# A change to a kernel

A Trainium2 kernel in raw Bass for eight cores. Each change is traced through the code before it is run; then its result is given, and at the end why.

## The inputs

From the reference program:

~~~python
kernel_name = 'mk_flamingo_gated_d2_seqx_r4_c56b54'
~~~

The reference program's inputs, by name, type and shape, before any split over the cores:

~~~text
x: float32 [16, 112, 256]
ctx_768: float32 [16, 375, 192]
mask_BxS2_bk0: bool [16, 375]
g_xattn: float32 [2]
g_ffn: float32 [2]
L0_xattn_ln_x_g: float32 [192]
L0_xattn_ln_x_b: float32 [192]
L0_xattn_ln_l_g: float32 [256]
L0_xattn_ln_l_b: float32 [256]
L0_xattn_qn_g: float32 [64]
L0_xattn_kn_g: float32 [64]
L0_xattn_Wq: float32 [256, 256]
L0_xattn_Wkv: float32 [512, 192]
L0_xattn_Wlkv: float32 [512, 256]
L0_xattn_Wo: float32 [256, 256]
L0_xattn_bo: float32 [256]
L0_ffn_gate_query: float32 [16, 256]
L0_ffn_log_temp: float32 []
L0_ffn_w1: float32 [16, 256, 1024]
L0_ffn_b1: float32 [16, 1024]
L0_ffn_w2: float32 [16, 1024, 256]
L0_ffn_b2: float32 [16, 256]
L1_xattn_Wq: float32 [256, 256]
L1_xattn_bq: float32 [256]
L1_xattn_Wk: float32 [192, 256]
L1_xattn_bk: float32 [256]
L1_xattn_Wv: float32 [192, 256]
L1_xattn_bv: float32 [256]
L1_xattn_Wo: float32 [256, 256]
L1_xattn_bo: float32 [256]
L1_ffn_attn_norm_w: float32 [256]
L1_ffn_ffn_norm_w: float32 [256]
L1_ffn_wq: float32 [256, 256]
L1_ffn_wk: float32 [256, 256]
L1_ffn_wv: float32 [256, 256]
L1_ffn_wo: float32 [256, 256]
L1_ffn_router_w: float32 [256, 8]
L1_ffn_w1: float32 [8, 256, 512]
L1_ffn_w3: float32 [8, 256, 512]
L1_ffn_w2: float32 [8, 512, 256]
L1_ffn_freqs_cis: float32 [512, 16]
~~~

## The kernel

This version passes the check below. Parts that the changes do not touch are left out, as marked.

~~~python
from contextlib import ExitStack
import concourse.bass as bass
from concourse import mybir
F32 = mybir.dt.float32
F16 = mybir.dt.float16
U8 = mybir.dt.uint8
ALU = mybir.AluOpType
ACT = mybir.ActivationFunctionType
AX = mybir.AxisListType
CORES = 8
B_ALL = 16
B = B_ALL // CORES
S, D = 112, 256
C, CD = 375, 192
CT, CP = 3, 125
CF = CD // 2
DC = D // 128
H0, HD0 = 4, 64
KEYS0 = C + S
# ... lines 20 to 22 left out
E0, F0, CAP = 16, 1024, 64
# ... lines 24 to 32 left out
M_PIECES = {"xa1": range(0, 3), "sa": range(3, 3 * 4), "ex1": range(3 * 4, 3 * E1)}
LN_EPS = 1e-5
RMS_EPS = 1e-6
RMS_MIN_SQ = 1e-16
NEG = -1e9
MASKED = 1e30
COLS, ROWS = {}, {}
# ... lines 40 to 50 stand in the diff
    shape[axis] = n
    return ap.broadcast_to(shape)
class Chain:
    def __init__(self, eng, sem, base=0):
        self.eng, self.sem, self.base, self.n = eng, sem, base, 0
    def __call__(self, instruction):
        self.n += 1
        instruction.then_inc(self.sem, 1)
        self.eng.wait_ge(self.sem, self.base + self.n)
class Core:
    def __init__(self, nc, inputs, out):
        self.nc, self.inp, self.out = nc, inputs, out
# ... lines 63 to 71 left out
    def row(self, name, c=0, n=None, parts=S):
        at, width = ROWS[name]
        return self.rows[0:parts, at + c:at + c + (width - c if n is None else n)]
class Stage:
    def __init__(self, core, name):
        self.core, self.nc, self.name, self.stack = core, core.nc, name, ExitStack()
# ... lines 78 to 85 left out
        return self.stack.enter_context(self.nc.psum_tensor(f"{self.name}_{name}", [128, cols], dt))
    def sem(self, name):
        self.core.spent.append(self.nc.alloc_semaphore(name=f"{self.name}_{name}"))
        return self.core.spent[-1]
def after(eng, sem, value):
    if not (isinstance(value, int) and value <= 0):
        eng.wait_ge(sem, value)
# ... lines 93 to 121 stand in the diff
    banks = {("cT", b, j): f"score{j}" for b in range(B) for j in range(2)}
    banks.update({("xT", b, 0): f"ptb{b}" for b in range(B)})
    banks.update({("kT", 0, j): f"ptb{j}" for j in range(2)})
    banks.update({("qT", b, 0): f"outb{b}" for b in range(B)})
    banks.update({("pv", b, j): f"outb{b}" for b in range(B) for j in range(H0)})
    banks.update({("sc", b, j): f"score{j % 2}" for b in range(B) for j in range(H0)})
    banks.update({("pt", b, j): f"ptb{j % 2}" for b in range(B) for j in range(H0)})
# ... lines 129 to 132 left out
def xa0_at(what, b, j=0):
    return nth(XA0_PE, what, b, j)
def l0_xattn_stage(core):
    nc, inp = core.nc, core.inp
    def keep(name, shape, dt=F32):
        return core.stack.enter_context(nc.sbuf_tensor(name, shape, dt))
    core.stored = core.stack.enter_context(nc.semaphore("stored"))
    core.x = keep("x_tokens", [S, B, D])
    core.x_sums = keep("x_sums", [S, B, 6])
    core.ident = keep("ident", [128, 128])
    core.cols = keep("cols", [128, NCOLS])
    core.rows = keep("rows", [128, NROWS])
    core.half = keep("minus_half", [128, 64])
    core.identh = keep("ident_half", [128, 128], F16)
    core.gate_query = keep("gate_query", [128, DC, B, B * E0])
    core.gate = keep("gate_tanh", [128, 4])
    core.w_staged = core.w0_stack.enter_context(nc.sbuf_tensor("w0_staged", [128, STAGES, W0], F32))
    core.w_first = core.w0_stack.enter_context(nc.sbuf_tensor("w0_first", [128, RING, 2, W0], F16))
    core.w_second = core.w0_stack.enter_context(nc.sbuf_tensor("w0_second", [128, RING, W0], F32))
    with Stage(core, "xa0") as st:
# ... lines 153 to 155 left out
        xmom, xve, xrstd, xve2 = st.sb("xmom", [S, B, 2]), st.sb("xve", [S, B]), st.sb("xrstd", [S, B]), st.sb("xve2", [S, B])
        wkv = st.sb("wkv", [CF, 2, 2 * D])
        wl = st.sb("wl", [128, DC, 3 * D])
        wo = st.sb("wo", [128, DC, D])
        masks = st.sb("masks", [S, B, C], U8)
        maskadd = st.sb("maskadd", [S, B, KEYS0])
        bo = st.sb("bo", [S, D])
        gains = st.sb("gains", [S, HD0])
        cn = ctx
        xn = st.sb("xn", [S, B, D])
        cT = st.sb("cT", [CF, B, 2, C])
        xT = st.sb("xT", [128, B, DC, S])
        kv = st.sb("kv", [CP, B, CT, 2 * D])
        lat = st.sb("lat", [S, B, 3 * D])
        unit_k = st.sb("unit_k", [CP, B, CT, D])
        unit_kq = st.sb("unit_kq", [S, B, 2 * D])
        ssc, rrc = st.sb("ssc", [CP, B, CT * H0]), st.sb("rrc", [CP, B, CT * H0])
        ssl, rrl = st.sb("ssl", [S, B, 2 * H0]), st.sb("rrl", [S, B, 2 * H0])
        kc16, kl16 = st.sb("kc16", [CP, B, CT, H0, 2 * HD0], F16), st.sb("kl16", [S, B, H0, 2 * HD0], F16)
        q16, qlow = st.sb("q16", [S, B, H0, 2 * HD0], F16), st.sb("qlow", [S, B, H0, HD0], F16)
        kT = st.sb("kT", [128, B, H0, KEYS0], F16)
        qT, qlowT = st.sb("qT", [128, B, H0 * S], F16), st.sb("qlowT", [HD0, B, H0 * S], F16)
        scores = st.sb("scores", [S, 3, KEYS0])
# ... lines 179 to 182 left out
        diag = st.sb("diag", [S, 2, S])
        add = ctx[0:S, 0, :, :].rearrange("p t d -> p (t d)")[:, 0:D]
        headsT = st.sb("headsT", [128, B, DC, S])
        banks = {name: st.bank(name) for name in dict.fromkeys(XA0_BANKS.values())}
        (x_in, rows_in, cols_in, ident_in, wkv_in, wl_in, wo_in, mask_in, gate_ready, half_ready, stats, var_ready,
         rstd_ready, const, zeroed, cn_ready, cT_written, cT_ready, xn_ready, xT_written, xT_ready, kv_written, lat_written,
# ... lines 189 to 201 stand in the diff
        core.high = {engine: st.sem(f"high_{engine}") for engine in ("act", "dve")}
        core.low = st.sem("low")
        kT_ready = (kT_act, kT_dve)
        pT_ready = {"act": pT_act, "dve": pT_dve}
        at = xa0_at
        def bank_of(*event):
            return banks[XA0_BANKS[event]]
        def kT_bank(b, j):
            return bank_of("kT", b, j)[:].bitcast(F16)[:, 0:2 * (CT * (CP + 1) + S)].rearrange("p (h s) -> p h s", h=2)
        def kT_parts(b, j):
            to, of = kT[:, b, 2 * j:2 * j + 2, :], kT_bank(b, j)
            tiles = CT * (CP + 1)
            return ((to[:, :, 0:C].rearrange("p h (t s) -> p h t s", t=CT),
                     of[:, :, 0:tiles].rearrange("p h (t s) -> p h t s", t=CT)[:, :, :, 0:CP]),
                    (to[:, :, C:KEYS0], of[:, :, tiles:tiles + S]))
# ... lines 217 to 221 left out
        def per_head(a):
            return a.rearrange("p (h d) -> p h d", d=HD0)
        with nc.Block() as block:
            @block.sync
            def _(sp):
                def context(b):
                    sp.dma_start(ctx[:, b, :, :], inp["ctx"][b, :, :].rearrange("(t p) d -> p t d", p=CP))\
                      .then_inc(ctx_in[b], 16)
# ... lines 230 to 241 stand in the diff
                    sp.dma_start(core.gate_query[:, :, b, b * E0:(b + 1) * E0],
                                 inp["gate_query"].rearrange("(c p) n -> p c n", p=128)).then_inc(gate_query_in, 16)
                for e in range(1, STAGES):
                    load_first(core, sp, e)
                for e in range(RING):
                    load_second(core, sp, e)
                sp.wait_ge(gate_query_in, 16 * B)
            @block.gpsimd
            def _(pool):
                pool.memset(core.half[:], -0.5).then_inc(half_ready, 1)
                pool.wait_ge(half_ready, 1)
# ... lines 253 to 261 stand in the diff
                power(crstd[:, 1, :], cve[:, 1, :], CP, CT)
                for j in EARLY:
                    split_low(core, pool, j)
            @block.vector
            def _(dve):
                def moments(n, out, sums_of, xs):
                    for k, x in enumerate(xs):
# ... lines 269 to 275 left out
                dve.memset(core.gate_query[:], 0.0).then_inc(zeroed, 1)
                steps = 0
                for what, b, j in XA0_DVE:
                    if what == "moments":
                        dve.wait_ge(ctx_in[b], 16)
                        moments(steps, lambda t: cmom[:, b, t, :], lambda t: csums[:, b, t, :],
                                [ctx[:, b, t, :] for t in range(CT)])
# ... lines 283 to 289 stand in the diff
                    if what == "x" and j == 0:
                        dve.wait_ge(x_in, 16)
                        moments(steps, lambda n: xmom[:, n, :], lambda n: core.x_sums[:, n, :],
                                [core.x[:, n, :] for n in range(B)])
# ... lines 294 to 300 stand in the diff
                            dve.wait_ge(stats, steps)
                        dve.tensor_scalar(xve2[:], xve2[:], LN_EPS, None, ALU.add).then_inc(var_ready, 1)
                    if what == "identh":
                        dve.wait_ge(ident_in, 16)
                        dve.tensor_copy(core.identh[:], core.ident[:]).then_inc(const, 1)
                    if what == "xn":
                        if b == 0:
                            dve.wait_ge(rstd_ready, 3)
                            dve.tensor_tensor(xrstd[:], xrstd[:], xve2[:], ALU.mult).then_inc(stats, 1)
                            steps += 1
# ... lines 311 to 323 stand in the diff
                        sq, per = unit_k[:, b, j, :], ssc[:, b, j * H0:(j + 1) * H0]
                        dve.wait_ge(kv_ready, at("kv", b, j))
                        dve.tensor_tensor(sq, kv[:, b, j, 0:D], kv[:, b, j, 0:D], ALU.mult).then_inc(sqc_ready, 1)
                        dve.wait_ge(sqc_ready, CT * b + j + 1)
                        dve.tensor_reduce(per, sq.rearrange("p (h d) -> p h d", h=H0), AX.X, ALU.add).then_inc(ssc_ready, 1)
                        if j == CT - 1:
                            dve.wait_ge(ssc_ready, (CT + 1) * b + CT)
                            dve.tensor_scalar(ssc[:, b, :], ssc[:, b, :], 1.0 / HD0, RMS_MIN_SQ, ALU.mult, ALU.max)\
                               .then_inc(ssc_ready, 1)
                    if what == "ssl":
                        kq = lat[:, b, 0:2 * D]
                        dve.wait_ge(lat_ready, at("lat", b, 0))
                        dve.tensor_tensor(unit_kq[:, b, :], kq, kq, ALU.mult).then_inc(sql_ready, 1)
                        dve.wait_ge(sql_ready, b + 1)
                        dve.tensor_reduce(ssl[:, b, :], unit_kq[:, b, :].rearrange("p (h d) -> p h d", h=2 * H0), AX.X,
                                          ALU.add).then_inc(ssl_ready, 1)
                        dve.wait_ge(ssl_ready, 2 * b + 1)
                        dve.tensor_scalar(ssl[:, b, :], ssl[:, b, :], 1.0 / HD0, RMS_MIN_SQ, ALU.mult, ALU.max)\
                           .then_inc(ssl_ready, 1)
                    if what == "unc":
                        dve.wait_ge(rrc_ready, b + 1)
                        dve.tensor_tensor(unit_pair(b, j),
                                          kv[:, b, :, 0:D].rearrange("p t (h d) -> p t h d", h=H0)[:, :, 2 * j:2 * j + 2, :],
                                          widen(rrc[:, b, :].rearrange("p (t h) -> p t h", h=H0)[:, :, 2 * j:2 * j + 2], 3, HD0),
                                          ALU.mult).then_inc(unitc_ready, 1)
                    if what == "unl":
                        l3 = per_head(unit_kq[:, b, :])
                        dve.wait_ge(rrl_ready, b + 1)
                        dve.tensor_tensor(l3, per_head(lat[:, b, 0:2 * D]), widen(rrl[:, b, :], 2, HD0), ALU.mult)\
                           .then_inc(unitl_ready, 1)
                        dve.wait_ge(unitl_ready, 2 * b + 1)
                        dve.wait_ge(const, 2)
                        dve.tensor_tensor(l3[:, H0:2 * H0, :], l3[:, H0:2 * H0, :], widen(gains[:], 1, H0), ALU.mult)\
                           .then_inc(unitl_ready, 1)
                    if what == "lol":
                        l3 = per_head(unit_kq[:, b, :])
                        dve.wait_ge(highl, 2 * b + 1)
                        dve.tensor_tensor(kl16[:, b, :, HD0:2 * HD0], l3[:, 0:H0, :], kl16[:, b, :, 0:HD0], ALU.subtract)\
# ... lines 362 to 364 left out
                        dve.tensor_tensor(qlow[:, b, :, :], l3[:, H0:2 * H0, :], q16[:, b, :, 0:HD0], ALU.subtract)\
                           .then_inc(lowl, 1)
                    if what == "loc":
                        pair = kc16[:, b, :, 2 * j:2 * j + 2, :]
                        dve.wait_ge(highc, 2 * b + j + 1)
                        dve.tensor_tensor(pair[:, :, :, HD0:2 * HD0], unit_pair(b, j), pair[:, :, :, 0:HD0], ALU.subtract)\
                           .then_inc(lowc, 1)
                    if what == "kT" and j == 1:
                        dve.wait_ge(kT_written, at("kT", b, j))
                        for to, of in kT_parts(b, j):
                            dve.tensor_copy(to, of).then_inc(kT_dve, 1)
                    if what == "sc":
# ... lines 377 to 383 stand in the diff
                                                 op1=ALU.min, accum_out=top[:, b, j:j + 1]).then_inc(scores_ready, 1)
                    if what == "diag":
                        i = at("sc", b, j)
                        dve.wait_ge(probs_ready, i)
                        dve.reciprocal(rtotal[:, b, j:j + 1], total[:, b, j:j + 1]).then_inc(rtotal_ready, 1)
                        dve.wait_ge(rtotal_ready, i)
                        after(dve, pt_written, i - 2)
                        dve.tensor_scalar(diag[:, i % 2, :], core.ident[0:S, 0:S], rtotal[:, b, j:j + 1], None, ALU.mult)\
                           .then_inc(diag_ready, 1)
                    if what == "pt" and XA0_PT_BY[j] == "dve":
                        i = at("pt", b, j)
                        dve.wait_ge(pt_written, i)
# ... lines 396 to 401 stand in the diff
                        dve.wait_ge(x_updated, 2 * at("wo", b) - 1)
                        dve.tensor_tensor(core.x[:, b, :], core.x[:, b, :], add, ALU.add).then_inc(x_updated, 1)
                        dve.wait_ge(x_updated, 2 * at("wo", b))
                        dve.bn_stats(core.x_sums[:, b, :], core.x[:, b, :])
            @block.scalar
            def _(act):
                act.dma_start(core.x[:], inp["x"].rearrange("b s d -> s b d")).then_inc(x_in, 16)
                act.dma_start(core.rows[:, 0:4], inp["rows"][:, 0:4].broadcast_to([128, 4])).then_inc(gates_in, 16)
                act.dma_start(core.cols[:], inp["cols"]).then_inc(cols_in, 16)
                act.preload_act_table_set("exp_and_others")
                act.wait_ge(gates_in, 16)
                act.activation(core.gate[:], core.rows[:, 0:4], ACT.Tanh).then_inc(gate_ready, 1)
                act.preload_act_table_set("natural_log_exp_and_others")
                act.wait_ge(cols_in, 16)
                for what, b, j in XA0_ACT:
                    if what == "split":
                        split_high(core, act, EARLY[j])
                    if what == "cT":
                        act.wait_ge(cT_written, at("cT", b, j))
                        act.activation(cT[:, b, j, :], bank_of("cT", b, j)[0:CF, 0:C], ACT.Identity,
                                       scale=core.col("lnx_g", j, parts=CF),
                                       bias=core.col("lnx_b", j, parts=CF)).then_inc(cT_ready, 1)
                    if what == "xT":
                        act.wait_ge(xT_written, at("xT", b))
# ... lines 426 to 428 left out
                    if what == "kv":
                        act.wait_ge(kv_written, at("kv", b, j))
                        act.activation(kv[:, b, j, :], bank_of("kv", b, j)[0:CP, :], ACT.Copy).then_inc(kv_ready, 1)
                    if what == "lat":
                        of = (slice(0, 2 * D), slice(2 * D, 3 * D))[j]
                        act.wait_ge(lat_written, at("lat", b, j))
                        act.activation(lat[:, b, of], bank_of("lat", b, j)[0:S, 0:of.stop - of.start], ACT.Copy)\
                           .then_inc(lat_ready, 1)
                    if what in ("rrc", "rrl"):
# ... lines 438 to 441 left out
                        act.wait_ge(rr_step, [e for e in XA0_ACT if e[0] in ("rrc", "rrl")].index((what, b, j)) + 1)
                        act.activation(rr[:, b, :], rr[:, b, :], ACT.Exp, scale=-0.5).then_inc(ready, 1)
                    if what == "hil":
                        l3 = per_head(unit_kq[:, b, :])
                        act.wait_ge(unitl_ready, 2 * b + 1)
                        act.activation(kl16[:, b, :, 0:HD0], l3[:, 0:H0, :], ACT.Copy).then_inc(highl, 1)
# ... lines 448 to 450 left out
                    if what == "hic":
                        act.wait_ge(unitc_ready, 2 * b + j + 1)
                        act.activation(kc16[:, b, :, 2 * j:2 * j + 2, 0:HD0], unit_pair(b, j), ACT.Copy).then_inc(highc, 1)
                    if what == "kT" and j == 0:
                        act.wait_ge(kT_written, at("kT", b, j))
                        for to, of in kT_parts(b, j):
                            act.activation(to, of, ACT.Copy).then_inc(kT_act, 1)
                    if what == "qT":
                        act.wait_ge(qT_written, at("qT", b))
                        both = bank_of("qT", b, 0)[:].bitcast(F16)
                        act.activation(qT[:, b, :], both[:, 0:H0 * S], ACT.Copy).then_inc(qT_ready, 1)
                        act.activation(qlowT[:, b, :], both[0:HD0, H0 * S:2 * H0 * S], ACT.Copy).then_inc(qT_ready, 1)
# ... lines 463 to 467 left out
                    if what == "pt" and XA0_PT_BY[j] == "act":
# ... lines 469 to 471 left out
                        act.activation(pT[:, i % 2, :], bank_of("pt", b, j)[0:CP, 0:4 * S], ACT.Copy).then_inc(pT_act, 1)
                    if what == "hT":
                        act.wait_ge(pv_written, at("pv", b, H0 - 1))
                        act.activation(headsT[:, b, :, :].rearrange("p c s -> p (c s)"), bank_of("pv", b, 0)[:, 0:DC * S],
                                       ACT.Copy).then_inc(hT_ready, 1)
            @block.tensor
            def _(pe):
                idc, ids = core.ident[0:CP, 0:CP], core.ident[0:S, 0:S]
                pe.wait_ge(ident_in, 16)
                def wait_read(what, b, j):
# ... lines 482 to 485 left out
                    elif what == "pv":
                        pe.wait_ge(hT_ready, b + 1)
# ... lines 488 to 492 left out
                for what, b, j in XA0_PE:
# ... lines 494 to 507 left out
                    if what == "kv":
                        pe.wait_ge(cT_ready, at("cT", b, 1))
# ... lines 510 to 515 left out
                    if what == "lat":
                        pe.wait_ge(xT_ready, DC * at("xT", b))
# ... lines 518 to 524 left out
                    if what == "kT":
                        pe.wait_ge(lowc, 2 * b + j + 1)
                        pe.wait_ge(lowl, 2 * b + 1)
                        pe.wait_ge(const, 1)
# ... lines 529 to 542 left out
                    if what == "sc":
# ... lines 544 to 548 left out
                        pe.matmul(o, qlowT[:, b, of], kT[0:HD0, b, j, :], start=False, stop=True).then_inc(sc_written, 1)
# ... lines 550 to 557 left out
                    if what == "pv":
                        i = at("pt", b, j)
                        pe.wait_ge(*pT_made(b, j))
                        pe.wait_ge(lat_ready, at("lat", b, 1))
                        pe.wait_ge(kv_ready, at("kv", b, CT - 1))
# ... lines 563 to 568 left out
                    if what == "wo":
                        pe.wait_ge(hT_ready, b + 1)
# ... lines 571 to 574 left out
                        last.then_inc(wo_written, 1)
def load_first(core, sp, e):
    if e >= STAGES:
        wait_split(core, sp, e - STAGES)
    sp.dma_start(core.w_staged[:, e % STAGES, :].rearrange("p (c f) -> p c f", f=F0),
                 core.inp["w1"][e, :, :].rearrange("(c p) f -> p c f", p=128)).then_inc(core.first_in[e % STAGES], 16)
def load_second(core, sp, e, used=None):
    if e >= RING:
        sp.wait_ge(used, e - RING + 1)
    sp.dma_start(core.w_second[:, e % RING, :].rearrange("p (c f) -> p c f", f=D),
                 core.inp["w2"][e, :, :].rearrange("(c p) f -> p c f", p=128)).then_inc(core.second_in[e % RING], 16)
def wait_split(core, eng, e):
    eng.wait_ge(core.low, (e + 1) * PIECES)
def split_high(core, eng, j, used=None):
# ... lines 589 to 593 left out
    to, staged = core.w_first[:, e % RING, 0, at], core.w_staged[:, e % STAGES, at]
# ... lines 595 to 615 left out
class ContextPrep:
    def __init__(self, core, st):
# ... lines 618 to 620 left out
        self.core, self.inp = core, core.inp
        core.k1, core.k2 = (keep(n, [128, B, H1 // HG, C], F16) for n in ("k1", "k2"))
        core.v = keep("v", [CP, B, CT, H1, 2 * VW], F16)
        core.xa1_wq, core.xa1_wo = (keep(n, [128, DC, D]) for n in ("xa1_wq", "xa1_wo"))
# ... lines 625 to 627 left out
        self.cT = st.sb("cT", [CF, B, 2, 2, C], F16)
        self.khi, self.klow = (st.sb(n, [128, 3, C], F16) for n in ("khi", "klow"))
        self.banks = [st.bank(f"front{n}") for n in range(FRONT_BANKS)]
        (self.wkv_in, self.ctx_in, self.rest_in, self.whi_ready, self.wlo_ready, self.ones_ready, self.cT_written, self.cT_hi,
         self.cT_lo, self.k_written, self.khi_ready, self.klow_ready, self.k2_ready, self.k1_ready, self.v_written, self.v_hi,
         self.v_lo) = (st.sem(n) for n in
# ... lines 634 to 639 left out
    def load(self, sp):
        sp.dma_start(self.wkv[:], self.inp["w1kv"].rearrange("(c p) n -> p c n", p=CF)).then_inc(self.wkv_in, 16)
# ... lines 642 to 644 left out
        for dst, src in ((self.core.xa1_wq, "w1q"), (self.core.xa1_wo, "w1o")):
            sp.dma_start(dst[:], self.inp[src].rearrange("(c p) n -> p c n", p=128)).then_inc(self.rest_in, 16)
    def pe(self, pe, event):
        what, b, j = event
        n = CTX_EVENTS.index(event)
        if n >= FRONT_BANKS:
            of = CTX_EVENTS[n - FRONT_BANKS]
            pe.wait_ge({"cT": self.cT_lo, "k": self.k1_ready, "v": self.v_lo}[of[0]], self.at(*of))
# ... lines 653 to 659 left out
        if what == "k":
            pe.wait_ge(self.cT_lo, self.at("cT", b, 1))
# ... lines 662 to 671 left out
    def act(self, act, event):
        what, b, j = event
        n, bank = self.at(*event), self.bank(event)
        if what == "cT":
            act.wait_ge(self.cT_written, n)
            act.activation(self.cT[:, b, j, 0, :], bank[0:CF, 0:C], ACT.Copy).then_inc(self.cT_hi, 1)
# ... lines 678 to 687 left out
        what, b, j = event
# ... lines 689 to 698 left out
        what, b, j = event
# ... lines 700 to 712 left out
def routing_stage(core, keep):
    nc, inp = core.nc, core.inp
    BE = B * E0
    BLK = 32
    PADDED = 4 * BLK
    core.norm_hi = keep("norm_hi", [S, B, D], F16)
    core.norm_lo = keep("norm_lo", [S, B, D], F16)
    core.place = keep("place", [S, BE])
    core.gates = keep("gates", [S, BE])
    core.b1 = keep("b1", [128, E0, F0 // 128])
    core.b2 = keep("b2", [128, E0, D])
    with Stage(core, "route") as st:
        core.biases_in = st.sem("biases_in")
        prep = ContextPrep(core, st)
        moments, ve, rstd = st.sb("moments", [S, B, 2]), st.sb("ve", [S, B]), st.sb("rstd", [S, B])
        xn = st.sb("xn", [S, B, D])
        xT = st.sb("xT", [128, B, DC * S])
        invt = st.sb("invt", [BE, 1])
        rows = st.sb("rows", [BE, PADDED])
# ... lines 732 to 744 left out
        (dve_step, normed, hi_ready, xT_written, xT_ready, logits_written, t_ready, u_ready,
         e_ready, s_ready, l_ready, v_ready, ul_ready, aff_ready, place_written, tscale, var_ready, rstd_ready) = (
            st.sem(n) for n in "dve_step normed hi_ready xT_written xT_ready logits_written t_ready u_ready "
            "e_ready s_ready l_ready v_ready ul_ready aff_ready place_written tscale var_ready rstd_ready".split())
        with nc.Block() as block:
            @block.sync
            def _(sp):
                prep.load(sp)
                sp.dma_start(core.b1[:].rearrange("p e f -> p (e f)"), inp["b1"]).then_inc(core.biases_in, 16)
# ... lines 754 to 759 left out
            def _(pool):
                pool.wait_ge(var_ready, 1)
                pool.tensor_tensor(rstd[:], ve[:], core.half[0:S, 0:B], ALU.pow).then_inc(rstd_ready, 1)
# ... lines 763 to 772 left out
            def _(dve):
# ... lines 774 to 777 left out
                dve.tensor_scalar(ve[:], moments[:, :, 1], LN_EPS, None, ALU.add).then_inc(var_ready, 1)
                dve.memset(rows[:], 0.0)
                dve.memset(ones[:], 1.0)
                dve.wait_ge(rstd_ready, 1)
# ... lines 782 to 785 left out
                dve.tensor_copy(core.norm_hi[:], xn[:]).then_inc(hi_ready, 1)
# ... lines 787 to 795 left out
                for i in range(SINKHORN):
# ... lines 797 to 806 left out
                    dve.tensor_reduce(um[:], rows[:, 0:S], AX.X, ALU.max, negate=True).then_inc(u_ready, 1)
# ... lines 808 to 832 left out
            def _(act):
                act.preload_act_table_set("natural_log_exp_and_others")
                act.activation(invt[:], core.row("log_temp", parts=BE), ACT.Exp, scale=-1.0).then_inc(tscale, 1)
                for b in range(B):
                    act.wait_ge(xT_written, B)
                    act.activation(xT[:, b, :], xTb[:, b * DC * S:(b + 1) * DC * S], ACT.Copy).then_inc(xT_ready, 1)
                act.wait_ge(prep.wkv_in, 16)
                act.activation(prep.wh[:], prep.wkv[:], ACT.Copy).then_inc(prep.whi_ready, 1)
                for i in range(SINKHORN):
# ... lines 842 to 849 left out
                    act.activation(v[:], rows[:, 0:S], ACT.Exp, bias=um[:], accum_out=us[:]).then_inc(v_ready, 1)
# ... lines 851 to 855 left out
                act.activation(aff[:], rows[:, 0:S], ACT.Exp).then_inc(aff_ready, 1)
# ... lines 857 to 879 left out
def experts0_stage(core, keep):
    nc = core.nc
    FC = F0 // 128
    SLOTS = B * CAP
# ... lines 884 to 886 left out
    with Stage(core, "ex0") as st:
# ... lines 888 to 891 left out
        xT = st.sb("xT", [128, 2, 2, DC, SLOTS], F16)
# ... lines 893 to 898 left out
        sc = [st.bank(f"sc{b}") for b in range(B)]
        pickTb = [bank[:].bitcast(F16) for bank in sc]
        (const, pick_ready, gat_written, xT_ready, gates_written, slot_gate_ready, pickT_written, pickT_ready,
         hid_written, h_ready, y_written, yf_ready, yhi_ready, ylo_ready, sc_written, x_updated) = (st.sem(n) for n in
# ... lines 903 to 905 left out
        with nc.Block() as block:
# ... lines 907 to 917 left out
            def _(dve):
                place = core.place[:].rearrange("p (b e) -> p e b", e=E0)
                for first, last in ((0, 1), (1, E0)):
                    n = last - first
                    dve.tensor_tensor(pick[:, first:last, :, :],
                                      core.row("iota").unsqueeze(1).unsqueeze(1).broadcast_to([S, n, B, CAP]),
                                      widen(place[:, first:last, :], 3, CAP), ALU.is_equal).then_inc(pick_ready, 1)
                gates = core.gates[:].unsqueeze(2)
                dve.tensor_copy(gates16[:, :, 0:1], gates).then_inc(const, 1)
                dve.wait_ge(const, 1)
                dve.tensor_tensor(gates16[:, :, 1:2], gates, gates16[:, :, 0:1], ALU.subtract).then_inc(const, 1)
# ... lines 929 to 954 left out
                for b in range(B):
                    dve.wait_ge(sc_written, E0)
                    dve.tensor_tensor(core.x[:, b, :], core.x[:, b, :], sc[b][0:S, 0:D], ALU.add).then_inc(x_updated, 1)
                for b in range(B):
                    dve.wait_ge(x_updated, b + 1)
# ... lines 960 to 994 left out
            def _(pe):
# ... lines 996 to 1040 left out
                for i in range(E0 + 2):
# ... lines 1042 to 1045 left out
                    if i == 0:
                        pe.wait_ge(const, 2)
# ... lines 1048 to 1067 left out
    def of(g, what, n=1, i=0):
# ... lines 1069 to 1084 left out
def l1_xattn_stage(core, keep):
    nc, inp = core.nc, core.inp
    NC = H1 // HG
    W = HG * S
    wq, wo, k1, k2, v = core.xa1_wq, core.xa1_wo, core.k1, core.k2, core.v
    core.s_wqk, core.s_wv = keep("s_wqk", [128, DC, 2 * D]), keep("s_wv", [128, DC, D])
    core.s_wo, core.router = keep("s_wo", [128, DC, D]), keep("router", [128, DC, E1])
    core.freqs = keep("freqs", [S, HD1])
    core.q1, core.q2 = (keep(n, [S, B, NC, HG * DIAGONAL], F16) for n in ("q1", "q2"))
    q1, q2 = core.q1, core.q2
    core.s_kk, core.s_v = keep("s_kk", [S, B, 2, H1 * PAD], F16), keep("s_v", [S, B, H1, 2 * VW], F16)
    core.causal_heads, core.ident_scaled = keep("causal_heads", [S, W], F16), keep("ident_scaled", [S, W], F16)
    with Stage(core, "xa1") as st:
        moments, ve, rstd = st.sb("moments", [S, B, 2]), st.sb("ve", [S, B]), st.sb("rstd", [S, B])
        bo, bq = st.sb("bo", [S, D]), st.sb("bq", [S, D])
        xn = st.sb("xn", [S, B, D])
        xT = st.sb("xT", [128, B, DC, S])
# ... lines 1102 to 1115 left out
        (sa_in, sa_zeroed, stats, var_ready, rstd_ready, const, zeroed_q1, zeroed_q2, normed, xT_written, xT_ready, q_written, q_step,
         q_ready, q1T_written, q1T_ready, max_written, m_ready, q2T_written, q2T_ready, st_written, probs_ready,
         ph_ready, pl_dve, pl_pool, pv_written, norm_step, heads_ready, hT_written, hT_ready, wo_written, x_updated) = (
            st.sem(n) for n in
# ... lines 1120 to 1122 left out
        def at(what, b, j=0):
# ... lines 1124 to 1143 left out
        with nc.Block() as block:
            @block.sync
            def _(sp):
                for dst, src in ((core.s_wqk, "s_wqk"), (core.s_wv, "s_wv"), (core.s_wo, "s_wo"), (core.router, "router")):
                    sp.dma_start(dst[:], inp[src].rearrange("(c p) n -> p c n", p=128)).then_inc(sa_in, 16)
                sp.dma_start(core.freqs[:], inp["freqs"][0:S, :]).then_inc(sa_in, 16)
                sp.dma_start(causal[:], inp["causal"]).then_inc(sa_in, 16)
# ... lines 1151 to 1153 left out
            def _(pool):
                pool.wait_ge(var_ready, 1)
                pool.tensor_tensor(rstd[:], ve[:], core.half[0:S, 0:B], ALU.pow).then_inc(rstd_ready, 1)
# ... lines 1157 to 1178 left out
            def _(dve):
# ... lines 1180 to 1183 left out
                dve.tensor_scalar(ve[:], moments[:, :, 1], LN_EPS, None, ALU.add).then_inc(var_ready, 1)
                dve.tensor_scalar(bq[:], core.row("bq1"), HD1 ** -0.5, None, ALU.mult).then_inc(const, 1)
                dve.tensor_scalar(bo[:], core.row("bo1"), core.gate[0:S, 1:2], None, ALU.mult).then_inc(const, 1)
                for what, b, j in XA1_ORDER:
                    if what in mix_read:
                        mix = mix_bank((what, b, j))
                    if what == "x":
                        dve.wait_ge(rstd_ready, 1)
# ... lines 1192 to 1196 left out
                    if what == "q":
                        n = at("q", b)
                        dve.wait_ge(q_written, n)
                        dve.wait_ge(const, 2)
# ... lines 1201 to 1228 left out
                    if what == "norm":
# ... lines 1230 to 1232 left out
                        dve.wait_ge(pv_written, at("pv", b, hs.stop - 1))
# ... lines 1234 to 1242 left out
                        dve.tensor_tensor(mine, mine, core.row("bv1").rearrange("p (h d) -> p h d", d=HD1)[:, hs, :], ALU.add)\
                           .then_inc(heads_ready, 1)
                    if what == "wo" and j == DC - 1:
                        n = at("wo", b, j)
                        dve.wait_ge(wo_written, n)
                        dve.scalar_tensor_tensor(out=add[:, b, :], in0=mix[0:S, 0:D], scalar=core.gate[0:S, 1:2],
                                                 in1=bo[:], op0=ALU.mult, op1=ALU.add).then_inc(x_updated, 1)
                        dve.wait_ge(x_updated, n - 1)
                        dve.tensor_tensor(core.x[:, b, :], core.x[:, b, :], add[:, b, :], ALU.add).then_inc(x_updated, 1)
                        dve.wait_ge(x_updated, n)
                        dve.bn_stats(core.x_sums[:, b, :], core.x[:, b, :])
            @block.scalar
            def _(act):
                act.preload_act_table_set("natural_log_exp_and_others")
                highs = iter(M_PIECES["xa1"])
                for what, b, j in XA1_ORDER:
# ... lines 1259 to 1279 left out
                    if what == "hT":
                        act.wait_ge(hT_written, at("hT", b, j))
                        act.activation(headsT[:, b, j, :], mix[:, 0:S], ACT.Copy).then_inc(hT_ready, 1)
            @block.tensor
            def _(pe):
                ids, idh = core.ident[0:S, 0:S], core.identh[0:S, 0:S]
                for what, b, j in XA1_ORDER:
                    if what in mix_read:
                        mix = mix_bank((what, b, j))
                    if (what, b, j) in XA1_MIX and XA1_MIX.index((what, b, j)) >= len(mixb):
                        w, b1, j1 = XA1_MIX[XA1_MIX.index((what, b, j)) - len(mixb)]
                        pe.wait_ge(mix_read[w], at(w, b1, DC - 1 if w == "wo" else j1))
# ... lines 1292 to 1336 left out
                    if what == "wo":
                        pe.wait_ge(hT_ready, at("hT", b, j))
                        pe.matmul(mix[0:S, 0:D], headsT[:, b, j, :], wo[:, j, :], start=(j == 0), stop=(j == DC - 1))\
                          .then_inc(wo_written, 1)
# ... lines 1341 to 1386 left out
def l1_self_attn_stage(core, keep):
    nc = core.nc
    NC = H1 // HG
    W = HG * S
    core.base = keep("base", [S, B, D])
    core.hT = keep("hT", [128, 2, DC, B * S], F16)
    core.logits = keep("logits", [S, B, E1])
    wqk, wv, wo, router, freqs = core.s_wqk, core.s_wv, core.s_wo, core.router, core.freqs
    q1, q2, kk, v = core.q1, core.q2, core.s_kk, core.s_v
    with Stage(core, "sa") as st:
        moments, ve, rstd, ms, rms = (st.sb("moments", [S, B, 2]), *(st.sb(n, [S, B]) for n in ("ve", "rstd", "ms", "rms")))
        cosr, sinr = st.sb("cosr", [S, HD1]), st.sb("sinr", [S, HD1])
        xr = st.sb("xr", [S, B, D])
        xT = st.sb("xT", [128, B, DC, S])
        t1, t2 = st.sb("t1", [S, B, 2 * D]), st.sb("t2", [S, B, 2 * D])
        qk = st.sb("qk", [S, B, 2, H1, HD1])
        kT = st.sb("kT", [128, B, 2, NC, S], F16)
# ... lines 1404 to 1426 left out
        def at(what, b, j=0):
            return nth(SA_ORDER, what, b, j)
        def bank_of(what, b, j=0):
# ... lines 1430 to 1536 left out
                        dve.tensor_tensor(core.base[:, b, :], core.base[:, b, :], bank_of("wo", b)[0:S, 0:D], ALU.add)\
# ... lines 1538 to 1697 left out
def experts1_stage(core, keep):
    nc = core.nc
    FC = F1 // 128
    W = B * S
    place_mixture(core, keep, E1)
    with Stage(core, "ex1") as st:
# ... lines 1704 to 1708 left out
        split = st.sb("split", [128, 2, 2, FC, W], F16)
# ... lines 1710 to 1843 left out
    core = Core(nc, inputs, out)
# ... lines 1845 to 1869 left out
def kernel(**inputs):
# ... lines 1871 to 1891 left out
    rows = {
# ... lines 1893 to 1911 left out
    for core in range(CORES):
# ... lines 1913 to 1937 left out
~~~

## The check

Each version is built for the chip and then run in the instruction-level simulator with its race detector on. The run must end, and the outputs must be finite and agree with the reference within bounds. A version can fail by a data race, a semaphore race, a deadlock, NaN or inf, wrong values, a read of memory that it has not written, or a refusal by the build. The simulator fills memory that was never written with NaN and refuses most reads of bytes that still belong to an earlier tile. The race detector takes semaphore waits and drains, with what follows from them, as order. Queue order serves between TensorE's matmuls and transposes, except in the row-tile case below; on another engine it does not order a compute instruction's write after an earlier compute instruction's read, whatever the distance. It also counts as data races, when nothing orders them, two engines on one PSUM bank and 32-partition quadrant, reads included; two matmuls from different row tiles of one tiling mode into one bank and quadrant; and two Pool instructions in which different Q7 cores both read or both write the same 16 partitions, the cores being counted from each operand's start partition. A wait on an engine's compute instruction covers its earlier compute instructions. Most reads of SBUF or PSUM bytes last written under another tensor's name are refused, padding included.

## Change 1, to the kernel above

~~~diff
--- before.py
+++ after.py
@@ -40,11 +40,13 @@
 for _name, _n in (("lnx_g", 2), ("lnx_b", 2), ("lnl_g", 2), ("lnl_b", 2),
                   ("bk", 4), ("pad_masks", 3), ("attn_w", 2), ("ffn_w", 2)):
     COLS[_name] = (sum(n for _, n in COLS.values()), _n)
-for _name, _n in (("g_xattn", 2), ("g_ffn", 2), ("log_temp", 1), ("bo0", D), ("bo1", D), ("bv1", D), ("bq1", D),
-                  ("iota", CAP), ("qn_g", HD0), ("kn_g", HD0)):
+for _name, _n in (("g_xattn", 2), ("g_ffn", 2), ("qn_g", HD0), ("kn_g", HD0), ("log_temp", 1), ("bo0", D), ("bo1", D),
+                  ("bv1", D), ("bq1", D), ("iota", CAP)):
     ROWS[_name] = (sum(n for _, n in ROWS.values()), _n)
 NCOLS = sum(n for _, n in COLS.values())
 NROWS = sum(n for _, n in ROWS.values())
+GAINS = slice(ROWS["qn_g"][0], ROWS["log_temp"][0])
+OTHERS = slice(ROWS["log_temp"][0], NROWS)
 def widen(ap, axis, n):
     ap = ap.unsqueeze(axis)
     shape = list(ap.shape)
@@ -93,29 +95,30 @@
 def nth(order, what, b, j=0):
     return [e for e in order if e[0] == what].index((what, b, j)) + 1
 XA0_PE = [
-    ("cT", 0, 0), ("cT", 0, 1), ("xT", 0, 0), ("kv", 0, 0), ("cT", 1, 0), ("cT", 1, 1), ("lat", 0, 0), ("kv", 0, 1),
-    ("kv", 0, 2), ("xT", 1, 0), ("kv", 1, 0), ("lat", 1, 0), ("lat", 0, 1), ("kT", 0, 0), ("kT", 0, 1), ("qT", 0, 0),
-    ("sc", 0, 0), ("sc", 0, 1), ("kv", 1, 1), ("pt", 0, 0), ("sc", 0, 2), ("kv", 1, 2), ("pv", 0, 0), ("pt", 0, 1),
+    ("cT", 0, 0), ("cT", 0, 1), ("xT", 0, 0), ("kv", 0, 0), ("kv", 0, 1), ("cT", 1, 0), ("cT", 1, 1), ("lat", 0, 0),
+    ("kv", 0, 2), ("kv", 1, 0), ("xT", 1, 0), ("kv", 1, 1), ("kT", 0, 0), ("kT", 0, 1), ("qT", 0, 0), ("lat", 1, 0),
+    ("lat", 0, 1), ("sc", 0, 0), ("sc", 0, 1), ("kv", 1, 2), ("pt", 0, 0), ("sc", 0, 2), ("pv", 0, 0), ("pt", 0, 1),
     ("sc", 0, 3), ("lat", 1, 1), ("pv", 0, 1), ("pt", 0, 2), ("pv", 0, 2), ("kT", 1, 0), ("kT", 1, 1), ("qT", 1, 0),
     ("pt", 0, 3), ("sc", 1, 0), ("sc", 1, 1), ("pv", 0, 3), ("pt", 1, 0), ("sc", 1, 2), ("wo", 0, 0), ("pv", 1, 0),
     ("pt", 1, 1), ("sc", 1, 3), ("pv", 1, 1), ("pt", 1, 2), ("pv", 1, 2), ("pt", 1, 3), ("pv", 1, 3), ("wo", 1, 0),
 ]
 XA0_ACT = [
-    ("cT", 0, 0), ("cT", 0, 1), ("xT", 0, 0), ("split", 0, 0), ("kv", 0, 0), ("cT", 1, 0), ("cT", 1, 1), ("lat", 0, 0),
-    ("split", 0, 1), ("rrl", 0, 0), ("kv", 0, 1), ("kv", 0, 2), ("hil", 0, 0), ("xT", 1, 0), ("rrc", 0, 0), ("kv", 1, 0),
-    ("hic", 0, 0), ("hic", 0, 1), ("lat", 1, 0), ("kT", 0, 0), ("qT", 0, 0), ("lat", 0, 1), ("rrl", 1, 0), ("sc", 0, 0),
-    ("kv", 1, 1), ("sc", 0, 1), ("kv", 1, 2), ("pt", 0, 0), ("sc", 0, 2), ("hil", 1, 0), ("lat", 1, 1), ("rrc", 1, 0),
+    ("cT", 0, 0), ("cT", 0, 1), ("xT", 0, 0), ("kv", 0, 0), ("kv", 0, 1), ("cT", 1, 0), ("cT", 1, 1), ("lat", 0, 0),
+    ("kv", 0, 2), ("rrl", 0, 0), ("rrc", 0, 0), ("kv", 1, 0), ("hil", 0, 0), ("hic", 0, 0), ("hic", 0, 1), ("xT", 1, 0),
+    ("kv", 1, 1), ("split", 0, 0), ("kT", 0, 0), ("qT", 0, 0), ("lat", 1, 0), ("lat", 0, 1), ("sc", 0, 0), ("kv", 1, 2),
+    ("sc", 0, 1), ("rrl", 1, 0), ("pt", 0, 0), ("sc", 0, 2), ("hil", 1, 0), ("rrc", 1, 0), ("split", 0, 1), ("lat", 1, 1),
     ("sc", 0, 3), ("pt", 0, 2), ("hic", 1, 0), ("hic", 1, 1), ("kT", 1, 0), ("qT", 1, 0), ("sc", 1, 0), ("sc", 1, 1),
     ("pt", 1, 0), ("hT", 0, 0), ("sc", 1, 2), ("sc", 1, 3), ("pt", 1, 2), ("hT", 1, 0),
 ]
 XA0_DVE = [
-    ("moments", 0, 0), ("x", 0, 0), ("cn", 0, 0), ("x", 0, 1), ("identh", 0, 0), ("xn", 0, 0), ("xn", 1, 0), ("moments", 1, 0),
-    ("cn", 1, 0), ("ssc", 0, 0), ("ssl", 0, 0), ("once", 0, 0), ("ssc", 0, 1), ("unl", 0, 0), ("ssc", 0, 2), ("lol", 0, 0),
-    ("unc", 0, 0), ("unc", 0, 1), ("loc", 0, 0), ("loc", 0, 1), ("kT", 0, 1), ("ssc", 1, 0), ("ssl", 1, 0), ("sc", 0, 0),
-    ("sc", 0, 1), ("unl", 1, 0), ("diag", 0, 0), ("ssc", 1, 1), ("sc", 0, 2), ("diag", 0, 1), ("ssc", 1, 2), ("pt", 0, 1),
-    ("lol", 1, 0), ("sc", 0, 3), ("diag", 0, 2), ("unc", 1, 0), ("unc", 1, 1), ("loc", 1, 0), ("loc", 1, 1), ("diag", 0, 3),
-    ("kT", 1, 1), ("pt", 0, 3), ("sc", 1, 0), ("sc", 1, 1), ("diag", 1, 0), ("sc", 1, 2), ("diag", 1, 1), ("wo", 0, 0),
-    ("pt", 1, 1), ("sc", 1, 3), ("diag", 1, 2), ("diag", 1, 3), ("pt", 1, 3), ("wo", 1, 0),
+    ("x", 0, 0), ("moments", 0, 0), ("x", 0, 1), ("cn", 0, 0), ("xn", 0, 0), ("xn", 1, 0), ("identh", 0, 0),
+    ("moments", 1, 0), ("cn", 1, 0), ("ssc", 0, 0), ("ssc", 0, 1), ("ssl", 0, 0), ("ssc", 0, 2), ("once", 0, 0),
+    ("unl", 0, 0), ("unc", 0, 0), ("unc", 0, 1), ("lol", 0, 0), ("loc", 0, 0), ("loc", 0, 1), ("once", 0, 1), ("kT", 0, 1),
+    ("ssc", 1, 0), ("ssc", 1, 1), ("sc", 0, 0), ("sc", 0, 1), ("ssl", 1, 0), ("diag", 0, 0), ("unl", 1, 0), ("ssc", 1, 2),
+    ("sc", 0, 2), ("diag", 0, 1), ("pt", 0, 1), ("lol", 1, 0), ("sc", 0, 3), ("diag", 0, 2), ("unc", 1, 0), ("unc", 1, 1),
+    ("loc", 1, 0), ("loc", 1, 1), ("diag", 0, 3), ("kT", 1, 1), ("pt", 0, 3), ("sc", 1, 0), ("sc", 1, 1), ("diag", 1, 0),
+    ("sc", 1, 2), ("diag", 1, 1), ("wo", 0, 0), ("pt", 1, 1), ("sc", 1, 3), ("diag", 1, 2), ("diag", 1, 3), ("pt", 1, 3),
+    ("wo", 1, 0),
 ]
 XA0_PT_BY = ("act", "dve", "act", "dve")
 def xa0_banks():
@@ -189,13 +192,13 @@
          kv_ready, lat_ready, sqc_ready, ssc_ready, sql_ready, ssl_ready, rr_step, rrc_ready, rrl_ready, unitc_ready,
          unitl_ready, highc, highl, lowc, lowl, kT_written, kT_act, kT_dve, qT_written,
          qT_ready, sc_written, scores_ready, probs_ready, rtotal_ready, diag_ready, pt_written, pT_act, pT_dve, pv_written,
-         hT_ready, wo_written, x_updated, gate_query_in, gates_in) = (st.sem(n) for n in
+         hT_ready, wo_written, x_updated, gate_query_in, gates_in, gains_in) = (st.sem(n) for n in
             "x_in rows_in cols_in ident_in wkv_in wl_in wo_in mask_in gate_ready half_ready stats var_ready "
             "rstd_ready const zeroed cn_ready cT_written cT_ready xn_ready xT_written xT_ready kv_written lat_written "
             "kv_ready lat_ready sqc_ready ssc_ready sql_ready ssl_ready rr_step rrc_ready rrl_ready unitc_ready "
             "unitl_ready highc highl lowc lowl kT_written kT_act kT_dve qT_written "
             "qT_ready sc_written scores_ready probs_ready rtotal_ready diag_ready pt_written pT_act pT_dve pv_written "
-            "hT_ready wo_written x_updated gate_query_in gates_in".split())
+            "hT_ready wo_written x_updated gate_query_in gates_in gains_in".split())
         ctx_in = [st.sem(f"ctx_in{b}") for b in range(B)]
         core.first_in = [st.sem(f"first_in{n}") for n in range(STAGES)]
         core.second_in = [st.sem(f"second_in{n}") for n in range(RING)]
@@ -230,12 +233,15 @@
                 context(0)
                 sp.dma_start(core.ident[:], inp["ident"]).then_inc(ident_in, 16)
                 sp.dma_start(wkv[:], inp["w0kv"].rearrange("(c p) n -> p c n", p=CF)).then_inc(wkv_in, 16)
+                context(1)
                 sp.dma_start(wl[:], inp["w0l"].rearrange("(c p) n -> p c n", p=128)).then_inc(wl_in, 16)
-                context(1)
-                load_first(core, sp, 0)
+                sp.dma_start(core.rows[:, GAINS], inp["rows"][:, GAINS].broadcast_to([128, GAINS.stop - GAINS.start]))\
+                  .then_inc(gains_in, 16)
                 sp.dma_start(masks[:].rearrange("p b c -> p (b c)"), inp["mask"].broadcast_to([S, B * C]))\
                   .then_inc(mask_in, 16)
-                sp.dma_start(core.rows[:, 4:NROWS], inp["rows"][:, 4:NROWS].broadcast_to([128, NROWS - 4])).then_inc(rows_in, 16)
+                load_first(core, sp, 0)
+                sp.dma_start(core.rows[:, OTHERS], inp["rows"][:, OTHERS].broadcast_to([128, NROWS - OTHERS.start]))\
+                  .then_inc(rows_in, 16)
                 sp.dma_start(wo[:], inp["w0o"].rearrange("(c p) n -> p c n", p=128)).then_inc(wo_in, 16)
                 sp.wait_ge(zeroed, 1)
                 for b in range(B):
@@ -253,9 +259,9 @@
                 def power(out, x, parts, n):
                     pool.tensor_tensor(out, x, core.half[0:parts, 0:n], ALU.pow).then_inc(rstd_ready, 1)
                 pool.wait_ge(var_ready, 1)
+                power(xrstd[:], xve[:], S, B)
+                pool.wait_ge(var_ready, 2)
                 power(crstd[:, 0, :], cve[:, 0, :], CP, CT)
-                pool.wait_ge(var_ready, 2)
-                power(xrstd[:], xve[:], S, B)
                 pool.wait_ge(var_ready, 3)
                 power(xve2[:], xve2[:], S, B)
                 pool.wait_ge(var_ready, 4)
@@ -283,7 +289,7 @@
                         steps += 2
                         dve.tensor_scalar(cve[:, b, :], cmom[:, b, :, 1], LN_EPS, None, ALU.add).then_inc(var_ready, 1)
                     if what == "cn":
-                        dve.wait_ge(rstd_ready, 1 if b == 0 else 4)
+                        dve.wait_ge(rstd_ready, 2 if b == 0 else 4)
                         for t in range(CT):
                             dve.tensor_scalar(cn[:, b, t, :], ctx[:, b, t, :], cmom[:, b, t, 0:1], crstd[:, b, t:t + 1],
                                               ALU.subtract, ALU.mult).then_inc(cn_ready, 1)
@@ -294,7 +300,7 @@
                         steps += 2
                         dve.tensor_scalar(xve[:], xmom[:, :, 1], LN_EPS, None, ALU.add).then_inc(var_ready, 1)
                     if what == "x" and j == 1:
-                        dve.wait_ge(rstd_ready, 2)
+                        dve.wait_ge(rstd_ready, 1)
                         for x in (xmom[:, :, 1], xve2[:]):
                             dve.tensor_tensor(xve2[:], x, xrstd[:], ALU.mult).then_inc(stats, 1)
                             steps += 1
@@ -311,13 +317,12 @@
                             dve.wait_ge(stats, steps)
                         dve.tensor_scalar(xn[:, b, :], core.x[:, b, :], xmom[:, b, 0:1], xrstd[:, b:b + 1],
                                           ALU.subtract, ALU.mult).then_inc(xn_ready, 1)
-                    if what == "once":
-                        dve.memset(maskadd[:, :, C:KEYS0], 0.0)
-                        dve.wait_ge(gate_ready, 1)
-                        dve.wait_ge(rows_in, 16)
+                    if what == "once" and j == 0:
+                        dve.wait_ge(gains_in, 16)
                         dve.scalar_tensor_tensor(out=gains[:], in0=core.row("qn_g"), scalar=HD0 ** -0.5, in1=core.row("kn_g"),
                                                  op0=ALU.mult, op1=ALU.mult).then_inc(const, 1)
-                        dve.tensor_scalar(bo[:], core.row("bo0"), core.gate[0:S, 0:1], None, ALU.mult).then_inc(const, 1)
+                    if what == "once" and j == 1:
+                        dve.memset(maskadd[:, :, C:KEYS0], 0.0)
                         dve.wait_ge(mask_in, 16)
                         dve.tensor_scalar(maskadd[:, :, 0:C], masks[:], -1.0, MASKED, ALU.add, ALU.mult).then_inc(const, 1)
                     if what == "ssc":
@@ -377,7 +382,7 @@
                         i = at("sc", b, j)
                         dve.wait_ge(sc_written, i)
                         if i == 1:
-                            dve.wait_ge(const, 4)
+                            dve.wait_ge(const, 3)
                         after(dve, pt_written, i - 3)
                         dve.tensor_tensor_reduce(out=scores[:, i % 3, :], in0=bank_of("sc", b, j)[0:S, 0:KEYS0],
                                                  in1=maskadd[:, b, :], scale=-1.0, scalar=3e38, op0=ALU.add,
@@ -396,6 +401,11 @@
                         after(dve, pv_written, i - 2)
                         dve.tensor_copy(pT[:, i % 2, :], bank_of("pt", b, j)[0:CP, 0:4 * S]).then_inc(pT_dve, 1)
                     if what == "wo":
+                        if b == 0:
+                            dve.wait_ge(gate_ready, 1)
+                            dve.wait_ge(rows_in, 16)
+                            dve.tensor_scalar(bo[:], core.row("bo0"), core.gate[0:S, 0:1], None, ALU.mult).then_inc(const, 1)
+                            dve.wait_ge(const, 4)
                         dve.wait_ge(wo_written, at("wo", b))
                         dve.scalar_tensor_tensor(out=add, in0=bank_of("wo", b, 0)[0:S, 0:D], scalar=core.gate[0:S, 0:1],
                                                  in1=bo[:], op0=ALU.mult, op1=ALU.add).then_inc(x_updated, 1)
~~~

### Trace

1. The hunks, in order.
 - ROWS: `qn_g`, `kn_g` move ahead of `log_temp`; new slices GAINS and OTHERS.
 - `XA0_PE`, `XA0_ACT`, `XA0_DVE` are reordered; DVE's "once" splits into j=0 and j=1.
 - New semaphore `gains_in`.
 - SP: `context(1)` goes earlier, the rows load splits in two, `load_first` goes after masks.
 - Pool: xrstd's power goes before crstd[0]'s.
 - DVE: rstd_ready thresholds swap (cn 2, x 1); "once" is split; `sc` waits const 3; `bo` moves to "wo" with const 4.

2. Row columns. g_xattn takes 0-1, g_ffn 2-3, qn_g 4-67, kn_g 68-131, log_temp 132, bo0 133-388, bo1 389-644, bv1 645-900, bq1 901-1156, iota 1157-1220; NROWS is 1221. GAINS is 4:132 and OTHERS 132:1221. With ACT's 0:4 the three DMAs cover every column once, without overlap. `core.gate` still reads 0:4, the same names as before. Does the host fill by position in the old order? `rows = {` shows a dict keyed by name, but its packing is left out; no printed line shows a mismatch.

3. Readers of rows. `gains` reads qn_g and kn_g after `dve.wait_ge(gains_in, 16)`; that semaphore has one DMA of 16, so the full count means landed data, as the Trainium skill's DMA page says. `bo` reads bo0 after `rows_in` 16, again one DMA. The later stages' log_temp, iota and bo1 are read after this block, in which DVE still waits `rows_in`. The tuple and the name string both gain one name at the end, so the unpacking matches.

4. Pool and DVE around rstd. DVE order: x(0,0) raises var_ready to 1 (xve), moments 0 to 2 (cve[0]), x(0,1) to 3 (xve2), moments 1 to 4. Pool: wait 1, power xrstd, rstd_ready 1; wait 2, power crstd[0], 2; wait 3, xve2, 3; wait 4, crstd[1], 4. x(0,1) waits 1 and reads xrstd: right. cn 0 waits 2 and reads crstd[:,0]: right. xn waits 3 and multiplies xrstd by xve2: right. cn 1 waits 4. No cycle: x(0,1) needs only var_ready 1, and cn 0 comes after it. cn writes ctx in place after bn_stats read it; rstd_ready 2 follows from var_ready 2, which follows those reads. That order is carried by semaphores.

5. The `stats` counter. steps goes 0, 2 (x), 4 (moments 0), 6 (x j=1), 7 (xn), 9 (moments 1). Each call passes the running `steps`, so thresholds follow the new order; part of the body of `moments` is left out but takes n as its base.

6. `const`. DVE increments: identh 1, gains 2 (once 0), maskadd 3 (once 1), bo 4 (wo 0). identh at position 7 precedes once(0,0). PE's kT waits 1 and gets identh. unl waits 2 and gets gains, since once(0,0) precedes unl(0,0). sc waits 3, from once(0,1), ahead of sc(0,0). The maskadd memset has no increment, but the following tensor_scalar on DVE has, and a wait on it covers the memset. wo waits 4 before reading bo, so the same-engine read that the Vector page calls unsafe without a semaphore has one. b=1 follows on the same engine. The gate pointer scalar is guarded by `gate_ready` there, ahead of the first use.

7. Counts by `at` need the same order per kind on PE and its readers. kv: 00,01,02,10,11,12 on PE and ACT. lat: 00,10,01,11 on both. cT, xT, sc, pt and kT keep index order. rrl, rrc: index comes from XA0_ACT itself. ssc on DVE: 00,01,02,10,11,12, so `CT * b + j + 1` and `(CT + 1) * b + CT` (3, 7) hold. hil and lol, hic and loc, unc: ordered by b, then j. A disagreement could have read a tile early; none is found.

8. Banks. score: cT00, cT01, cT10, cT11, then sc; ptb: xT0 and xT1, kT00 and kT01, then pt; outb: qT then pv. These relative orders are unchanged. For ptb1, xT(1,0) stands before kT(0,1) on PE. The banks of kv, lat, wo and kT(1,j) and most of `wait_read` are left out. PE now issues kv00, kv01, lat00, kv02, kv10, kv11, lat10, lat01, kv12, lat11, and ACT evacuates them in exactly that order, so a wait on an earlier reader of any of these banks never names a later ACT event.

9. Deadlock, first part. SP has no wait before `zeroed`, which is DVE's early memset. DVE reaches cn 1 with no need of PE. PE kv00, kv01 need cT(0,1); ACT runs cT00, cT01, xT0, kv00, kv01, then cT10 and cT11. DVE ssc00, ssc01, ssl0 and ssc02 need kv00, kv01, lat00, kv02, all ahead of ACT's rrl0 and rrc0. unl needs rrl_ready 1, unc rrc_ready 1. ACT kv10 sits between rrc0 and hil0; PE kv10 needs cT11 only, plus a bank. hil0 and hic need unl and unc, and DVE does unl, unc, unc before lol waits for highl. ACT xT1 waits on PE xT1, which follows kv10, before PE blocks at kT00 on lowc. ACT kv11 likewise. Then loc00, loc01 release kT.

10. Does once(0,1) between loc and kT(0,1) block? It waits `mask_in`, whose DMA SP issues unconditionally. ACT's split 0 waits on weight loads whose first is issued without a wait. Neither closes a cycle.

11. Deadlock, middle. ACT after kT00: qT0, lat10, lat01, sc00, kv12, sc01, rrl1, pt00. DVE: kT01, ssc10, ssc11, sc00, sc01, ssl1, diag00, unl1, ssc12, sc02. ssl1 needs lat_ready 2, lat(1,0), earlier on ACT. rrl1 needs ssl1, which needs nothing of rrl1. diag00 needs ACT sc00. unl1 needs rrl1, which needs only sc01 first. PE pt00 needs diag00, issued before unl1, so ACT's pt00 resolves. ssc12 needs kv12, ahead of sc01 on ACT. PE sc02 follows pt00.

12. Deadlock, end. DVE lol1 waits hil1, which on ACT follows sc02 (DVE sc02 is earlier). rrc1 needs ssc12, earlier. ACT lat11 needs PE lat11, after PE sc03, whose bank score1 DVE sc01 has freed. DVE sc03 then ACT sc03, diag02, pt02. unc10 needs rrc1; hic follows pt02 on ACT, pt02 needs diag02, which DVE issues before unc10. loc releases kT10. From there the lists match the old tail, and wo's new waits are on a DMA, an early ACT tanh and its own increment.

13. Reuse hazards. unl overwrites unit_kq squares after rrl_ready, which rests on ssl's reduction; unc overwrites unit_k after rrc_ready. kv, lat, kc16 and xn are indexed by b, so order shifts reuse nothing. The scores slots keep `pt_written, i - 3`.

14. Weighing. No fault is met in the printed lines. The riskiest new access is the late bo read by wo, closed by `dve.wait_ge(const, 4)`; next is cn's crstd read, closed by threshold 2. What remains open is the unseen host packing and the unseen bank map. The forecast is a pass.

Verdict before the run: it passes the check (chance of passing: 88 in 100).

### Result

The version passed the check.

## Why change 1 passed

A near version failed with a semaphore race:

~~~text
SemaphoreRace: DVE (I-162) waits for semaphore $102 xa0_rows_in >= 16, which can be met by SP (I-57) (incremented it to 16) and also by SP (I-60) (incremented it to 32): on hardware the wait may pass after either.
~~~

From that version to this one:

~~~diff
--- before.py
+++ after.py
@@ -193,5 +193,5 @@
          unitl_ready, highc, highl, lowc, lowl, kT_written, kT_act, kT_dve, qT_written,
          qT_ready, sc_written, scores_ready, probs_ready, rtotal_ready, diag_ready, pt_written, pT_act, pT_dve, pv_written,
-         hT_ready, wo_written, x_updated, gate_query_in, gates_in) = (st.sem(n) for n in
+         hT_ready, wo_written, x_updated, gate_query_in, gates_in, gains_in) = (st.sem(n) for n in
             "x_in rows_in cols_in ident_in wkv_in wl_in wo_in mask_in gate_ready half_ready stats var_ready "
             "rstd_ready const zeroed cn_ready cT_written cT_ready xn_ready xT_written xT_ready kv_written lat_written "
@@ -199,5 +199,5 @@
             "unitl_ready highc highl lowc lowl kT_written kT_act kT_dve qT_written "
             "qT_ready sc_written scores_ready probs_ready rtotal_ready diag_ready pt_written pT_act pT_dve pv_written "
-            "hT_ready wo_written x_updated gate_query_in gates_in".split())
+            "hT_ready wo_written x_updated gate_query_in gates_in gains_in".split())
         ctx_in = [st.sem(f"ctx_in{b}") for b in range(B)]
         core.first_in = [st.sem(f"first_in{n}") for n in range(STAGES)]
@@ -237,5 +237,5 @@
                 sp.dma_start(wl[:], inp["w0l"].rearrange("(c p) n -> p c n", p=128)).then_inc(wl_in, 16)
                 sp.dma_start(core.rows[:, GAINS], inp["rows"][:, GAINS].broadcast_to([128, GAINS.stop - GAINS.start]))\
-                  .then_inc(rows_in, 16)
+                  .then_inc(gains_in, 16)
                 sp.dma_start(masks[:].rearrange("p b c -> p (b c)"), inp["mask"].broadcast_to([S, B * C]))\
                   .then_inc(mask_in, 16)
@@ -319,5 +319,5 @@
                                           ALU.subtract, ALU.mult).then_inc(xn_ready, 1)
                     if what == "once" and j == 0:
-                        dve.wait_ge(rows_in, 16)
+                        dve.wait_ge(gains_in, 16)
                         dve.scalar_tensor_tensor(out=gains[:], in0=core.row("qn_g"), scalar=HD0 ** -0.5, in1=core.row("kn_g"),
                                                  op0=ALU.mult, op1=ALU.mult).then_inc(const, 1)
@@ -404,5 +404,5 @@
                         if b == 0:
                             dve.wait_ge(gate_ready, 1)
-                            dve.wait_ge(rows_in, 32)
+                            dve.wait_ge(rows_in, 16)
                             dve.tensor_scalar(bo[:], core.row("bo0"), core.gate[0:S, 0:1], None, ALU.mult).then_inc(const, 1)
                             dve.wait_ge(const, 4)
~~~

The delicate place is the split of the rows load. `gains` needs only the GAINS columns and is made early. `bo` needs the OTHERS columns and is made at the first "wo". This version gives each DMA its own semaphore: GAINS ends in `.then_inc(gains_in, 16)` and OTHERS in `.then_inc(rows_in, 16)`. `dve.wait_ge(gains_in, 16)` and `dve.wait_ge(rows_in, 16)` can then each be met by one DMA only.

The near version had both DMAs add 16 to `rows_in`, and "once" waited `rows_in` >= 16. The message names that wait, DVE (I-162), and two increments that can meet it, SP (I-57) to 16 and SP (I-60) to 32. These are the GAINS and OTHERS loads. The wait of 32 at "wo" needed both and is not named.

The rule comes from the message, and the Trainium skill's DMA page supports it. Completion is not FIFO per issuing engine, and two DMAs in flight on one semaphore can fill a count before either has wholly landed. On a chip the near version could read unlanded `qn_g` or `kn_g` columns (not run). In the kernel before the change a single DMA on `rows_in` loaded columns 4 to NROWS, so its wait of 16 was unambiguous.

The trace in hindsight. The forecast was right. Step 3 decided it: "that semaphore has one DMA of 16", and the same for `rows_in`, which is exactly what the near version lacked. The recount gives OTHERS as 132 to 1221, rstd_ready 1 to 4 in Pool's order, and `const` at 1, 2, 3 and 4. Step 2 left the host packing open, step 8 the unseen banks and `wait_read`, and steps 5 and 10 leaned on partly omitted bodies of `moments` and `split_high`; the pass settles these for the simulator only. Step 14 ranked `bo` and `cn` as riskiest and passed over the `gains` wait that the near run shows to be the tight spot.

To carry over. When one DMA is split in two so that a consumer can start on the first part, check that the early wait's semaphore is raised by that part alone, or that the other part's increment is ordered after that wait or after the first part's increment: two DMAs in flight on one semaphore make a wait below their total ambiguous, whatever the issue order.
